# A change to a kernel

A Trainium2 kernel in raw Bass. Each change is traced through the code before it is run; then its result is given, and at the end why.

## The inputs

From the reference program:

~~~python
kernel_name = 'mk_conv_attn_hybrid_d2_conv_nchw96_f8f633'
~~~

The reference program's inputs, by name, type and shape:

~~~text
x: float32 [8, 96, 64, 64]
L0_conv_ln1_g: float32 [96]
L0_conv_ln1_b: float32 [96]
L0_conv_skip_scale: float32 [96]
L0_conv_ln2_g: float32 [96]
L0_conv_ln2_b: float32 [96]
L0_conv_skip_scale2: float32 [96]
L0_conv_in_proj_w: float32 [384, 96]
L0_conv_conv2d_w: float32 [192, 1, 3, 3]
L0_conv_conv2d_b: float32 [192]
L0_conv_x_proj_w: float32 [4, 38, 192]
L0_conv_dt_projs_w: float32 [4, 192, 6]
L0_conv_dt_projs_b: float32 [4, 192]
L0_conv_A_logs: float32 [768, 16]
L0_conv_Ds: float32 [768]
L0_conv_out_norm_g: float32 [192]
L0_conv_out_norm_b: float32 [192]
L0_conv_out_proj_w: float32 [96, 192]
L0_conv_cab_w1: float32 [32, 96, 3, 3]
L0_conv_cab_b1: float32 [32]
L0_conv_cab_w2: float32 [96, 32, 3, 3]
L0_conv_cab_b2: float32 [96]
L0_conv_ca_w1: float32 [3, 96, 1, 1]
L0_conv_ca_b1: float32 [3]
L0_conv_ca_w2: float32 [96, 3, 1, 1]
L0_conv_ca_b2: float32 [96]
L1_attn_Wqkv: float32 [96, 288]
L1_attn_bqkv: float32 [288]
L1_attn_Wff: float32 [96, 96]
L1_attn_bff: float32 [96]
L1_ffn_W1: float32 [384, 96]
L1_ffn_b1: float32 [384]
L1_ffn_W2: float32 [96, 384]
L1_ffn_b2: float32 [96]
~~~

## The kernel

This version passes the check below. Parts that the changes do not touch are left out, as marked.

~~~python
import concourse.bass as bass
import numpy as np
from concourse import mybir
from contextlib import ExitStack
F32 = mybir.dt.float32
BF16 = mybir.dt.bfloat16
F16 = mybir.dt.float16
F8 = mybir.dt.float8e5
ALU = mybir.AluOpType
ACT = mybir.ActivationFunctionType
AX_X = mybir.AxisListType.X
NB, C, H, W = 8, 96, 64, 64
L = H * W
DI = 2 * C
DA = 128
DR = DI - DA
NS = 16
# ... lines 18 to 21 left out
PIECE = DT0 + 2 * RANK
# ... lines 23 to 30 left out
CH = 512
NCH = L // CH
RPC = CH // W
SC = 1024
NSC = L // SC
PAD = W + 2
CRR = 16
# ... lines 38 to 43 left out
BRING = 2
# ... lines 45 to 47 left out
POOLED = (2, 5, 7, 10, 13, 15)
# ... lines 49 to 54 left out
def column_map():
    at, cols = 0, {}
# ... lines 57 to 63 left out
    ):
        cols[name] = (at, shape)
        at += int(np.prod(shape))
    return cols, at
def phase_columns():
    at, cols = 0, {}
    for name, shape in (("w_in", (512,)), ("w_x3", (NDIR, 3, XR3)), ("cab1", (3, C)), ("cab2", (3, C))):
        cols[name] = (at, shape)
        at += int(np.prod(shape))
    return cols, at
def setup_columns():
    at, cols = 0, {}
    for name, shape in (("conv_w", (9,)), ("a_log", (6, NS)), ("ds", (2, NDIR)), ("dt_w", (8, 128)), ("sel", (2, NS)), ("w1_t", (HID,)), ("w2_t", (MT, C))):
        cols[name] = (at, shape)
        at += int(np.prod(shape))
    return cols, at
def build(nc, x, weights, phase_weights, setup_weights, out, gate_dram, gn_dram):
    bc_dram = nc.dram_tensor("bc", (NDIR, 2, NS, L), F32, kind="Internal").ap()
    cols, n_cols = column_map()
# ... lines 83 to 86 left out
    def put(name, shape, dt):
        size = int(np.prod(shape[1:])) * (4 if dt == F32 else 2 if dt in (BF16, F16) else 1)
        t = nc.alloc_sbuf_tensor_at(name, shape, dt, offset=place[0])
        place[0] += (size + 31) // 32 * 32
        return t
    wt = put("wt", [128, n_cols], F32)
    conv_w = put("conv_w", [128, 9], F32)
    d_diag = put("d_diag", [128, 2, 128], F32)
# ... lines 95 to 100 stand in the diff
    b1_q8 = put("b1_q8", [128, MT], F8)
    b2_q8 = put("b2_q8", [C, 1], F8)
    b1_q = put("b1_q", [128, MT], F32)
    b2_q = put("b2_q", [C, 1], F32)
    carry = put("carry", [128, NS], F32)
# ... lines 106 to 115 left out
    def col(name, p=128, i=None):
        first, shape = cols[name]
        ap = wt[0:p, first:first + int(np.prod(shape))]
        if len(shape) == 2:
            ap = ap.rearrange("p (a b) -> p a b", a=shape[0])
        if len(shape) == 3:
            ap = ap.rearrange("p (a b c) -> p a b c", a=shape[0], b=shape[1])
        return ap if i is None else ap[:, i:i + 1]
    def phase_col(t, name, p=128):
        first, shape = pcols[name]
        first -= post_col if first >= post_col else x3_col if first >= x3_col else 0
        ap = t[0:p, first:first + int(np.prod(shape))]
# ... lines 128 to 132 left out
    def scol(t, name, p=128):
        first, shape = scols[name]
# ... lines 135 to 149 left out
    ua = big("ua", 0)
    ur = big("ur", KB16)
# ... lines 152 to 156 left out
    hi, mid, low = ([at(f"{n}{i}", [PIECE, L], BF16, o) for i, o in enumerate(where)]
                    for n, where in (("hi", (B1, 4 * KB16)), ("mid", (B1 + HALF, 4 * KB16 + HALF)),
                                     ("low", (C0 + 512 + 4096, 5 * KB16))))
    ya = big("ya", 4 * KB16)
    yr = big("yr", 5 * KB16)
    KB4 = SC * 4
    scan_place = iter(range(B0, B0 + 64 * KB4, KB4))
    def scan_buf(name, ring=None):
        first = [next(scan_place) for _ in range(ring or 1)][0]
# ... lines 166 to 169 left out
    yrc = big("yrc", 0, DR)
    sqa = big("sqa", KB16)
    sqr = big("sqr", 2 * KB16, DR)
    rs = big("rs", 3 * KB16)
    gate_a2 = big("gate_a2", B0)
    gate_r2 = big("gate_r2", B1, DR)
    gn_2 = big("gn_2", B2, C)
    x1 = big("x1", KB16, C)
    cen2 = big("cen2", 2 * KB16, C)
    sq2 = big("sq2", 3 * KB16, C)
    rs2 = big("rs2", 0, C)
# ... lines 181 to 187 left out
    x2 = x1
# ... lines 189 to 207 left out
    with ExitStack() as ctx:
        ps2 = [ctx.enter_context(nc.psum_tensor(f"ps{i}", [128, SC], F32)) for i in range(4)]
        ps = [[t[:, s * CH:(s + 1) * CH] for s in range(SLOTS)] for t in ps2]
        names = """w_loaded w_in_loaded post_w_loaded setup_act setup_dve setup_pool setup_d
        x_nat_in x_tok_in gn_stats gn_dve mean_mm gn_mm gn_act scales_ready x_turned gn_scaled gn_ready
        ln1_mean_mm ln1_centered ln1_squared ln1_var_mm ln1_log ln1_rsqrt ln1_unit ln1_ready pads_zero
        xi_mm xi_out xr_mm xr_out za_mm za_out zr_mm zr_out gn_stored gates_ready gates_stored
        conv_mm u_ready conv_r ur_ready xp_mm xp_hi xp_out xp_rest xp_mid xp_low
        parts_zero bc_stored parts_in
# ... lines 217 to 223 stand in the diff
        t1_mean_mm t1_centered t1_squared t1_var_mm t1_log t1_rsqrt tn_ready tn_one kv_mm kv_copied kvt_mm
        kvt_out m_mm m_out f_mm f_out attn_mm x3_ready
        t2_mean_mm t2_centered t2_squared t2_var_mm t2_log t2_rsqrt q1_ready h_mm h_half h_biased h_quant
        y_mm y_half y_biased y_ready stored""".split()
        S = {n: ctx.enter_context(nc.semaphore(n)) for n in names}
# ... lines 229 to 236 left out
        with nc.Block() as block:
            @block.sync
            def _(sp):
                sp.dma_start(wt[:, :], weights).then_inc(S["w_loaded"], 16)
# ... lines 241 to 245 left out
            def _(act):
                act.wait_ge(S["w_loaded"], 64 + 16 * GROUPS)
                nc.scalar.activation(a_neg[:, :, :], scol(setup, "a_log"), ACT.Exp).then_inc(S["setup_act"], 1)
            @block.vector
# ... lines 250 to 255 stand in the diff
                src = scol(setup, "dt_w", XR3)
                nc.vector.tensor_copy(dt_w[:, 0, :, :], src).then_inc(S["setup_dve"], 1)
                dve.wait_ge(S["setup_dve"], 1)
                nc.vector.tensor_tensor(dt_r[:, :, :], src, dt_w[:, 0, :, :], ALU.subtract).then_inc(S["setup_dve"], 1)
# ... lines 260 to 263 left out
                nc.vector.tensor_reduce(d_sum[:, :], scol(setup, "ds"), AX_X, ALU.add).then_inc(S["setup_d"], 1)
                dve.wait_ge(S["setup_d"], 1)
                for i in range(2):
                    nc.vector.tensor_scalar(d_diag[:, i, :], col("ident"), d_sum[:, i:i + 1], None, ALU.mult)
# ... lines 268 to 275 left out
                nc.vector.tensor_scalar(a_neg[:, :, :], a_neg[:, :, :], -1.0, None, ALU.mult)
                dve.wait_ge(S["setup_pool"], 1)
                w3 = phase_col(w_x3_sb, "w_x3")
                for g in range(2):
                    for order in range(2):
                        for i, src, lo_p, hi_p in ((order, order, 0, 128),
                                                   (2 + order, 2, DR * order, DR * order + DR)):
                            for to, st, first, count in ((NS * g, 2 * g, 3 * NS * order, NS),
                                                         (C_ROW + NS * g, 2 * g + 1, 3 * NS * order, NS),
                                                         (DT0 + RANK * g, 2 * g + order, 6 * NS, RANK)):
                                nc.vector.tensor_copy(w_xp[lo_p:hi_p, i, to:to + count],
                                                      w3[lo_p:hi_p, st, src, first:first + count])
# ... lines 288 to 293 left out
        def sl(j):
            return slice(j * CH, (j + 1) * CH) if isinstance(j, int) else bass.ds(j * CH, CH)
        def rows(j, by=0):
            return slice(j * RPC + by, j * RPC + by + RPC) if isinstance(j, int) else bass.ds(j * RPC + by, RPC)
        def rc(ap):
            return ap.rearrange("p (r w) -> p r w", w=W)
        def staggered(*stages):
            for t in range(NCH + max(lag for lag, _ in stages)):
                for lag, stage in sorted(stages, key=lambda s: -s[0]):
                    if 0 <= t - lag < NCH:
                        stage(t - lag)
        def wait_free(eng, freed, j, slots=1):
            if j >= slots:
                eng.wait_ge(freed, j - slots + 1)
        def ln_sum(pe, j, src, ready, bank, freed, done):
            pe.wait_ge(ready, j + 1)
            wait_free(pe, freed, j)
            pe.matmul(bank[0:C, :], col("ones_c", C), src[0:C, sl(j)], start=True, stop=True).then_inc(done, 1)
        def ln_center(dve, j, src, bank, mean_mm, cen, centered):
            dve.wait_ge(mean_mm, j + 1)
            dve.tensor_tensor(cen[:, sl(j)], src[0:C, sl(j)], bank[0:C, :], ALU.subtract).then_inc(centered, 1)
        def ln_square(act, j, cen, centered, sq, squared):
            act.wait_ge(centered, j + 1)
            act.activation(sq[:, sl(j)], cen[:, sl(j)], ACT.Square).then_inc(squared, 1)
        def ln_root(act, j, bank, var_mm, root, logged, done, p=C):
            act.wait_ge(var_mm, j + 1)
            act.activation(root[:, sl(j)], bank[0:p, :], ACT.Ln, bias=col("eps", p)).then_inc(logged, 1)
            act.wait_ge(logged, j + 1)
            act.activation(root[:, sl(j)], root[:, sl(j)], ACT.Exp, scale=-0.5).then_inc(done, 1)
        def ln_unit(dve, j, cen, root, rooted, unit, done):
            dve.wait_ge(rooted, j + 1)
            dve.tensor_tensor(unit[0:C, sl(j)], cen[:, sl(j)], root[:, sl(j)], ALU.mult).then_inc(done, 1)
        def prep_a(img):
            bank = dict(zip(("turn0", "turn1", "mean", "za", "var", "zr", "xi", "xr"), sum(ps, [])))
            with nc.Block() as block:
                @block.sync
                def _(sp):
                    sp.dma_start(w_in_sb[:, :], phase_weights[:, 0:x3_col]).then_inc(S["w_in_loaded"], 16)
                    sp.wait_ge(S["gn_ready"], NCH)
# ... lines 333 to 338 left out
                        pool.tensor_tensor(conv_diag[:, t, :], col("ident"), conv_w[:, t:t + 1].broadcast_to([128, 128]),
                                           ALU.mult)
                @block.scalar
                def _(act):
                    ln_exp_tables(act)
                    act.wait_ge(S["gn_mm"], 1)
                    act.activation(gn_small[:, 0:32], bank["xr"][0:C, 32:64], ACT.Ln,
                                   bias=col("eps", C)).then_inc(S["gn_act"], 1)
# ... lines 347 to 349 left out
                    def affine(j):
                        act.wait_ge(S["ln1_unit"], j + 1)
                        act.activation(cen1[:, sl(j)], cen1[:, sl(j)], ACT.Identity, bias=col("ln1", C, 1),
                                       scale=col("ln1", C, 0)).then_inc(S["ln1_ready"], 1)
                    def z_out(j):
                        act.wait_ge(S["za_mm"], j + 1)
                        act.copy(gate_a[:, sl(j)], bank["za"]).then_inc(S["za_out"], 1)
                        act.wait_ge(S["zr_mm"], j + 1)
                        act.copy(gate_r[:, sl(j)], bank["zr"][0:DR, :]).then_inc(S["zr_out"], 1)
# ... lines 359 to 363 left out
                def _(dve):
                    for j in range(NCH):
                        dve.bn_stats(rs1[:, 8 * j:8 * j + 6], x_nat[:, sl(j)]).then_inc(S["gn_stats"], 1)
                    dve.wait_ge(S["gn_stats"], NCH)
# ... lines 368 to 373 left out
                    dve.scalar_tensor_tensor(rs1[:, 67:68], rs1[:, 66:67], rs1[:, 66:67], rs1[:, 65:66],
                                             ALU.mult, ALU.add).then_inc(S["gn_dve"], 1)
# ... lines 376 to 379 left out
                    dve.scalar_tensor_tensor(gn_small[:, 32:64], bank["xr"][0:C, 0:32], -1.0, gn_small[:, 0:32],
                                             ALU.mult, ALU.mult).then_inc(S["scales_ready"], 1)
                    dve.wait_ge(S["scales_ready"], 1)
                    def normalise(j):
                        four = lambda ap: ap.rearrange("p (g t) -> p g t", g=4)
                        scale = gn_small[:, 4 * j:4 * j + 4].unsqueeze(2).broadcast_to([C, 4, 128])
# ... lines 386 to 405 left out
                def _(pe):
# ... lines 407 to 416 left out
                    def turn(j):
                        wait_free(pe, S["gn_scaled"], j, 2)
                        for q in range(4):
                            mm = pe.transpose(bank[f"turn{j % 2}"][0:C, q * 128:(q + 1) * 128], x_tok[:, 4 * j + q, :],
# ... lines 421 to 446 left out
        def prep_b():
            xp_bank = [ps[2 + i // SLOTS][i % SLOTS] for i in range(2 * SLOTS)]
            with nc.Block() as block:
# ... lines 450 to 484 left out
                def _(pe):
# ... lines 486 to 496 left out
                    for i in range(2 * NCH):
# ... lines 498 to 504 left out
                        else:
                            by_col = ua[:, :].rearrange("p (h w) -> p w h", w=W)[:, rows(j), :]
# ... lines 507 to 510 left out
                def _(act):
                    act.sem_inc(S["u_ready"], SLOTS)
                    with act.Fori(0, NCH // SLOTS) as pair_of:
# ... lines 514 to 523 left out
                        act.activation(ur[0:DR, part], conv_acc[0:DR, part], ACT.Silu,
                                       bias=col("conv_b", 128, 1)[0:DR, :])
                        turned = ur[DR:128, :].rearrange("p (w h) -> p h w", h=H)[:, bass.ds(pair_of * CRR, CRR), :]
                        act.activation(turned, rc(conv_acc[DR:128, part]), ACT.Silu,
                                       bias=col("conv_b", 128, 1)[DR:128, :]).then_inc(S["ur_ready"], 1)
                    def take(i):
# ... lines 530 to 535 left out
                        act.copy(xf, xp_bank[i % (2 * SLOTS)][0:XROWS, :]).then_inc(S["xp_out"], 1)
                    def middle(i):
                        o, j = divmod(i, NCH)
                        act.wait_ge(S["xp_rest"], i + 1)
                        act.copy(mid[o][:, sl(j)], rest[:, i % SLOTS, :]).then_inc(S["xp_mid"], 1)
# ... lines 541 to 546 left out
                def _(dve):
                    with dve.Fori(0, CONVR) as j:
                        acc = rc(conv_acc[:, bass.ds(j * CRC, CRC)])
                        for t in range(9):
                            tap = pad[1][:, bass.ds(j * CRR + t // 3, CRR), t % 3:t % 3 + W]
                            weight = col("conv_wr")[:, t:t + 1]
                            if t == 0:
                                dve.tensor_scalar(acc, tap, weight, None, ALU.mult).then_inc(S["conv_r"], 1)
# ... lines 555 to 576 left out
        def scan():
            pb, pc, py = ps2[0:2], ps2[2], ps2[3]
            def chunk_at(T, c):
                return c if T < 3 else NSC - 1 - c
            def span(first, n):
                return slice(first, first + n)
            def chunk(t, T, at):
                if T % 3 == 1:
                    return t[:, :].rearrange("p (h w) -> p w h", w=W)[:, span(at * (SC // H), SC // H), :]
                return t[:, span(at * SC, SC)]
            def like(t, T):
                return t.rearrange("p (w h) -> p w h", h=H) if T % 3 == 1 else t
# ... lines 589 to 602 left out
            with nc.Block() as block:
                @block.sync
                def _(sp):
                    def spread_row(T, at, kind, n, dst, landed):
                        if T % 3 < 2:
                            sp.dma_start(dst, bc_dram[2 * (T // 3) + kind, T % 3, n:n + 1, span(at * SC, SC)]
                                         .broadcast_to([128, SC])).then_inc(S[landed], 16)
                        else:
                            for h in range(2):
                                sp.dma_start(dst[DR * h:DR * h + DR, :],
                                             bc_dram[2 * (T // 3) + kind, h, n:n + 1, span(at * SC, SC)]
                                             .broadcast_to([DR, SC])).then_inc(S[landed], 16)
# ... lines 615 to 630 left out
                    def late(i):
                        if i < 4:
                            to_rows(sp, 1, 1, i // 2, i % 2).then_inc(S["bc_stored"], 16)
                        else:
                            p = (i - 4) // 4
                            which = to_parts if i % 2 == 0 else to_parts_dt
                            which(sp, 1, p, i // 2 % 2, (hi, mid, low)[p]).then_inc(S["parts_in"], 16)
# ... lines 638 to 644 left out
                def _(pe):
                    pe.sem_inc(S["summed"], CREDIT)
                    def spread(T, at, bank, n):
                        first = (0, 128, 64)[T % 3]
                        own = slice(0, 3 * NS) if T == 0 else slice(0, XR3)
                        for q in range(2):
                            mm = pe.matmul(bank[:, q * CH:(q + 1) * CH], sel[own, n, first:first + 128],
                                           part_cols(at, 2 * (T // 3), q, own), start=True, stop=True)
                        return mm
                    def pre_dt(T, at):
# ... lines 655 to 657 left out
                        for q in range(2):
                            for i, (k, w) in enumerate(ways):
                                for p in range(3):
                                    mm = pe.matmul(pc[:, q * CH:(q + 1) * CH], dt_w[own, p, w, :],
                                                   part_cols(at, k, q, own), start=(i == 0 and p == 0),
                                                   stop=(i == len(ways) - 1 and p == 2))
                        mm.then_inc(S["pre_mm"], 1)
                    def add_up(g, n):
                        if n == 0:
                            pe.wait_ge(S["y_taken"], g + CREDIT)
                        pe.wait_ge(S["weighted"], g * NS + n + 1 + CREDIT)
                        for q in range(2):
                            mm = pe.matmul(py[:, q * CH:(q + 1) * CH], col("ident"),
                                           state[:, slot(g, n), q * CH:(q + 1) * CH],
                                           start=(n == 0), stop=False)
                        mm.then_inc(S["summed"], 1)
# ... lines 674 to 683 stand in the diff
                                mm = pe.matmul(o, d_diag[:, T // 2, :] if T in (0, 2) else col("ident"),
                                               old[:, sl(2 * at + q)], start=False, stop=True)
                        return mm
                    def steps(T, c, previous, following):
                        g = c + T * NSC
                        at = chunk_at(T, c)
                        for n in range(NS):
# ... lines 691 to 693 left out
                            for m in SUMS_AT[n]:
                                if n >= OWN_FROM:
                                    add_up(g, m)
                                elif previous:
# ... lines 698 to 710 left out
                def _(act):
                    ln_exp_tables(act)
                    for q in ("carried", "y_taken"):
                        act.sem_inc(S[q], CREDIT)
                    def take_y(T, at, g):
                        if g == 0:
# ... lines 717 to 723 stand in the diff
                        act.copy(carry[:, n:n + 1], state[:, slot(g, n), last:last + 1]).then_inc(S["carried"], 1)
                    def softplus_abs(T, g):
                        bias = col("dt_b", 128, T)
                        act.wait_ge(S["pre_mm"], g + 1)
                        act.activation(zexp[:, :], pc[:, :], ACT.Abs, bias=bias).then_inc(S["dt_abs"], 1)
                    def softplus_relu(T, g):
                        act.activation(relu_v[:, :], pc[:, :], ACT.Relu, bias=col("dt_b", 128, T))\
                           .then_inc(S["dt_relu"], 1)
                    def softplus_exp(g):
                        act.wait_ge(S["dt_abs"], g + 1)
                        act.activation(zexp[:, :], zexp[:, :], ACT.Exp, scale=-1.0).then_inc(S["dt_exp"], 1)
                    def softplus_one(g):
                        act.wait_ge(S["dt_exp"], g + 1)
                        act.wait_ge(S["dt_relu"], g + 1)
                        act.activation(pc[:, :], zexp[:, :], ACT.Identity, bias=col("one")).then_inc(S["dt_one"], 1)
                    def softplus_ln(g):
                        act.wait_ge(S["dt_low"], g + 1)
                        act.activation(zexp[:, :], zexp[:, :], ACT.Ln, bias=col("one")).then_inc(S["dt_ln"], 1)
                    def delta_out(g):
                        act.wait_ge(S["du_ready"], g + 1)
                        act.wait_ge(S["decayed"], g * NS)
                        act.copy(delta[:, :], pc[:, :]).then_inc(S["delta_ready"], 1)
                    def steps(T, c, previous, following):
                        g = c + T * NSC
                        for n in range(NS):
# ... lines 749 to 751 left out
                            act.activation(pb[n % 2][:, :] if n in POOLED else decay[:, n % 2, :], delta[:, :], ACT.Exp,
                                           scale=a_neg[:, T, n:n + 1]).then_inc(S["decayed"], 1)
# ... lines 754 to 777 left out
                    act.copy(delta[:, :], pc[:, :]).then_inc(S["delta_ready"], 1)
# ... lines 779 to 782 left out
                def _(dve):
# ... lines 784 to 793 left out
                    def softplus_sum(g):
                        dve.wait_ge(S["dt_high"], g + 1)
                        dve.wait_ge(S["dt_ln"], g + 1)
                        dve.tensor_tensor(pc[:, :], zexp[:, :], pc[:, :], ALU.add).then_inc(S["delta_sum"], 1)
# ... lines 798 to 840 left out
                    dve.tensor_tensor(du[:, :], pc[:, :], u_of(0, 0), ALU.mult).then_inc(S["du_ready"], 1)
                    each_chunk(steps)
                @block.gpsimd
                def _(pool):
                    pool.sem_inc(S["weighted"], CREDIT)
                    pool.sem_inc(S["dbu_pooled"], CREDIT)
                    def times_b(T, c, i):
# ... lines 848 to 850 left out
                        last = POOLED[i - BRING] if i >= BRING else POOLED[i - BRING] - NS
                        pool.wait_ge(S["scanned"], g * NS + last + 1 + CREDIT)
                        pool.tensor_tensor(dbu[:, i % BRING, :], b_sb[:, i % BRING, :], du[:, :], ALU.mult)\
                            .then_inc(S["dbu_pooled"], 1)
                    def steps(T, c, previous, following):
                        g = c + T * NSC
                        for n in range(NS):
# ... lines 858 to 861 left out
                            pool.tensor_tensor(state[:, slot(g, n), :], state[:, slot(g, n), :], c_sb[:, n % CRING, :],
                                               ALU.mult).then_inc(S["weighted"], 1)
                    each_chunk(steps)
        def post_a(img):
            bank = dict(zip(("yr", "on_mean", "on_var", "out", "ln2_mean", "ln2_var", "cab1_0", "cab1_1"),
                            sum(ps, [])))
            with nc.Block() as block:
                @block.sync
                def _(sp):
                    sp.dma_start(gate_a2[:, :], gate_dram[0:DA, :]).then_inc(S["back_in"], 16)
                    sp.dma_start(gate_r2[:, :], gate_dram[DA:DI, :]).then_inc(S["back_in"], 16)
                    sp.dma_start(gn_2[:, :], gn_dram).then_inc(S["back_in"], 16)
                    sp.dma_start(post_w[:, :], phase_weights[:, post_col:n_pcols]).then_inc(S["post_w_loaded"], 16)
                    sp.wait_ge(S["x1_ready"], NCH)
# ... lines 876 to 894 stand in the diff
                        pe.matmul(bank["out"][0:C, :], col("w_out")[:, 0, :], ya[:, sl(j)], start=True, stop=False)
# ... lines 896 to 909 stand in the diff
                    def cab1(j):
                        pe.wait_ge(S["ln2_ready"], min(j + 2, NCH))
                        wait_free(pe, S["sides_out"], j, 2)
                        for t in range(3):
                            mm = pe.matmul(bank[f"cab1_{j % 2}"][0:C, :], phase_col(post_w, "cab1", C)[:, t, :],
                                           cpad[:, rows(j, t), :], start=(t == 0), stop=(t == 2))
                        mm.then_inc(S["cab1_mm"], 1)
# ... lines 917 to 922 left out
                    def cab2(j):
                        pe.wait_ge(S["gelu_out"], min(j + 2, NCH))
                        wait_free(pe, S["cb_out"], j, 2)
                        for t in range(3):
                            mm = pe.matmul(ps[0][j % 2][0:C, :], phase_col(post_w, "cab2", C)[:, t, :],
                                           hs[:, rows(j, t), :], start=(t == 0), stop=(t == 2))
                        mm.then_inc(S["cab2_mm"], 1)
                    staggered((0, cab1), (1, cab1_sum), (3, cab2))
                    pe.wait_ge(S["pooled"], NCH + 1)
# ... lines 932 to 937 left out
                def _(act):
                    ln_exp_tables(act)
                    def yr_copy(j):
                        act.wait_ge(S["yr_mm"], j + 1)
                        act.copy(yrc[:, sl(j)], bank["yr"][0:DR, :]).then_inc(S["yr_copied"], 1)
                    def on_square(j):
# ... lines 944 to 967 stand in the diff
                        for i in range(3):
                            dst, src = (slice(1, W), slice(0, W - 1)) if i == 0 else \
                                (slice(0, W), slice(0, W)) if i == 1 else (slice(0, W - 1), slice(1, W))
                            last = act.activation(hs[32 * i:32 * i + 32, rows(j, 1), dst],
                                                  rc(ps[2][j % 2][32 * i:32 * i + 32, :])[:, :, src],
                                                  ACT.Gelu, bias=col("cab1_b")[32 * i:32 * i + 32, :])
                        last.then_inc(S["gelu_out"], 1)
                    def cab2_out(j):
                        act.wait_ge(S["cab2_mm"], j + 1)
                        act.activation(cb[:, sl(j)], ps[0][j % 2][0:C, :], ACT.Identity,
                                       bias=col("cab2_b", C)).then_inc(S["cb_out"], 1)
                    staggered((1, gelu), (3, cab2_out))
                    act.wait_ge(S["ca1_mm"], 1)
                    act.activation(small[0:SQ3, 17:18], ps[1][0][0:SQ3, 0:1], ACT.Relu, bias=col("ca1_b", SQ3),
                                   scale=1.0 / L).then_inc(S["ca1_out"], 1)
                    act.wait_ge(S["ca2_mm"], 1)
                    act.activation(small[0:C, 18:19], ps[1][1][0:C, 0:1], ACT.Sigmoid,
# ... lines 985 to 990 stand in the diff
                    pool.memset(hs[:, :, :], 0.0).then_inc(S["hs_zero"], 1)
                @block.vector
                def _(dve):
# ... lines 994 to 1021 stand in the diff
                                                 ALU.mult, ALU.add).then_inc(S["x1_skipped"], 1)
                    dve.wait_ge(S["ln2_var_mm"], NCH)
                    side_rows = side[:, :].rearrange("p (r w) -> p r w", w=W)
                    dve.memset(side_rows[0:32, :, 0:1], 0.0).then_inc(S["side_zero"], 1)
                    dve.memset(side_rows[64:96, :, W - 1:W], 0.0).then_inc(S["side_zero"], 1)
                    def sides(j):
                        dve.wait_ge(S["cab1_mm"], j + 1)
                        for i in range(3):
                            dst, src = (slice(1, W), slice(0, W - 1)) if i == 0 else \
                                (slice(0, W), slice(0, W)) if i == 1 else (slice(0, W - 1), slice(1, W))
                            last = dve.tensor_copy(rc(side[32 * i:32 * i + 32, sl(j)])[:, :, dst],
                                                   rc(bank[f"cab1_{j % 2}"][32 * i:32 * i + 32, :])[:, :, src])
                        last.then_inc(S["sides_out"], 1)
                    def pool_sum(j):
                        dve.wait_ge(S["cb_out"], j + 1)
                        dve.tensor_reduce(small[0:C, 20 + j:21 + j], cb[:, sl(j)], AX_X, ALU.add)\
                           .then_inc(S["pooled"], 1)
                    staggered((0, sides), (4, pool_sum))
                    dve.wait_ge(S["pooled"], NCH)
                    dve.tensor_reduce(small[0:C, 16:17], small[0:C, 20:20 + NCH], AX_X, ALU.add)\
                       .then_inc(S["pooled"], 1)
        def post_b(img, b):
            bank = dict(zip(("t1_mean", "t1_var", "kv0", "kv1", "kvt", "m", "f"), sum(ps, [])))
            bank.update(zip(("attn", "t2_mean", "t2_var", "y", "h0", "h1", "h2"), sum(ps, [])))
            with nc.Block() as block:
# ... lines 1047 to 1057 left out
                def _(pe):
                    def kv_proj(j):
                        pe.wait_ge(S["tn_ready"], j + 1)
                        for i in (2 * j, 2 * j + 1):
                            wait_free(pe, S["kv_copied"], i, 2)
                            for q in range(2):
                                t = 2 * i + q
                                mm = pe.matmul(bank[f"kv{i % 2}"][:, q * 2 * C:(q + 1) * 2 * C],
                                               tn[:, t * 128:(t + 1) * 128], col("w_kv", C + 1),
                                               start=True, stop=True)
                            mm.then_inc(S["kv_mm"], 1)
                    def kv_sum(j):
                        pe.wait_ge(S["kv_copied"], 2 * j + 2)
                        for t in range(4 * j, 4 * j + 4):
                            mm = pe.matmul(bank["kvt"][0:C, 0:C], kv[:, t, C:2 * C], kv[:, t, 0:C],
                                           start=(t == 0), stop=(t == GROUPS - 1))
                        if j == NCH - 1:
                            mm.then_inc(S["kvt_mm"], 1)
# ... lines 1076 to 1098 left out
                    def back(j):
                        pe.wait_ge(S["h_quant"], j + 1)
                        wait_free(pe, S["y_half"], j)
                        for m in range(MT):
                            mm = pe.matmul(bank["y"][0:C, :], w2_q[:, m, :], h8[:, j % 2, m, :],
                                           start=(m == 0), stop=(m == MT - 1))
                        mm.then_inc(S["y_mm"], 1)
# ... lines 1106 to 1112 left out
                def _(act):
# ... lines 1114 to 1125 left out
                    act.copy(m_sb[:, :], bank["m"][0:C, 0:C]).then_inc(S["m_out"], 1)
                    def half(j):
                        if j >= 2:
                            act.wait_ge(S["h_biased"], j - 1)
                        for m in range(MT):
                            act.wait_ge(S["h_mm"], j * MT + m + 1)
                            act.copy(h16[:, j % 2, m, :], bank[f"h{m}"]).then_inc(S["h_half"], 1)
# ... lines 1133 to 1138 left out
                    def y_half(j):
# ... lines 1140 to 1142 left out
                        act.copy(y16[:, j % 2, :], bank["y"][0:C, :]).then_inc(S["y_half"], 1)
# ... lines 1144 to 1151 left out
                def _(dve):
                    def weigh(j):
                        if j == 0:
                            dve.wait_ge(S["ca_ready"], 1)
                            dve.wait_ge(S["x1_skipped"], NCH)
                        dve.scalar_tensor_tensor(x1[:, sl(j)], cb[:, sl(j)], small[0:C, 18:19], x1[:, sl(j)],
                                                 ALU.mult, ALU.add).then_inc(S["x2_ready"], 1)
# ... lines 1159 to 1178 left out
                    def bias_relu(j):
                        if j >= 2:
                            dve.wait_ge(S["h_quant"], j - 1)
                        for m in range(MT):
                            dve.wait_ge(S["h_half"], j * MT + m + 1)
                            last = dve.tensor_scalar(h16b[:, j % 2, m, :], h16[:, j % 2, m, :], b1_q[:, m:m + 1],
# ... lines 1185 to 1212 left out
    cols, n = column_map()
    scols, sn = setup_columns()
    pcols, pn = phase_columns()
    wt = _np.zeros((128, n), _np.float32)
    wp = _np.zeros((128, pn), _np.float32)
    ws = _np.zeros((128, sn), _np.float32)
    def put(name, value, p0=0):
        t, (first, shape) = (wt, cols[name]) if name in cols else (wp, pcols[name]) if name in pcols else \
            (ws, scols[name])
        value = _np.asarray(value)
        t[p0:p0 + value.shape[0], first:first + int(_np.prod(shape))] = value.reshape(value.shape[0], -1)
# ... lines 1224 to 1242 left out
        T, TR = 3 * (k // 2) + k % 2, 3 * (k // 2) + 2
# ... lines 1244 to 1262 left out
    on = _np.zeros((128, 2, 2), _np.float32)
# ... lines 1264 to 1312 left out
    wt, wp, ws = pack(inputs)
# ... lines 1314 to 1321 left out
~~~

## The check

Each version is built for the chip and then run in the instruction-level simulator with its race detector on. The run must end, and the outputs must be finite and agree with the reference within bounds. A version can fail by a data race, a semaphore race, a deadlock, NaN or inf, wrong values, a read of memory that it has not written, or a refusal by the build. The simulator fills memory that was never written with NaN and refuses most reads of bytes that still belong to an earlier tile.

## Change 1, to the kernel above

~~~diff
--- before.py
+++ after.py
@@ -95,6 +95,8 @@
     sel = put("sel", [XR3, NS, 2 * 128], BF16)
     dt_w = put("dt_w", [XR3, 3, 8, 128], BF16)
     a_neg = put("a_neg", [128, 6, NS], F32)
+    fold_w = put("fold_w", [128, 128], F32)
+    halves = put("halves", [128, 2, 128], F32)
     d_sum = put("d_sum", [128, 2], F32)
     w1_q = put("w1_q", [C, HID], F8)
     w2_q = put("w2_q", [128, MT, C], F8)
@@ -217,7 +219,7 @@
         pre_mm dt_abs dt_relu dt_exp dt_one dt_ln dt_low dt_high delta_sum delta_ready du_ready
         b_mm decayed dbu_ready dbu_pooled scanned carried weighted summed y_summed y_taken
         c_in_0 c_in_1 c_in_2 c_in_3 b_in_0 b_in_1
-        back_in yr_mm yr_copied on_mean_mm on_centered on_squared on_var_mm on_log on_rsqrt on_unit on_affine
+        back_in yr_mm yr_copied on_mean_mm on_centered on_squared sq_added on_var_mm on_log on_rsqrt on_unit
         gated out_mm x1_ready ln2_mean_mm ln2_centered ln2_squared ln2_var_mm ln2_log ln2_rsqrt ln2_unit
         cpad_zero side_zero ln2_ready hs_zero cab1_mm sides_out side_mm gelu_out cab2_mm cb_out pooled ca1_mm ca1_out ca2_mm ca_ready
         x_back x1_skipped x2_ready
@@ -250,6 +252,12 @@
             def _(dve):
                 dve.wait_ge(S["w_loaded"], 64 + 16 * GROUPS)
                 nc.vector.tensor_copy(conv_w[:, :], scol(setup, "conv_w"))
+                low, up = col("ident")[:, 0:DR], col("ident")[:, DR:128]
+                nc.vector.tensor_tensor(fold_w[:, 0:DR], low, up, ALU.add)
+                nc.vector.tensor_tensor(fold_w[:, DR:128], low, up, ALU.add)
+                nc.vector.memset(halves[:, :, :], 0.0)
+                for i in range(2):
+                    nc.vector.tensor_copy(halves[DR * i:DR * i + DR, i, :], col("ident")[DR * i:DR * i + DR, :])
                 for half in range(2):
                     nc.vector.tensor_copy(sel[:, :, half * 128:half * 128 + 128],
                                           scol(setup, "sel", XR3)[:, half, :].unsqueeze(2).broadcast_to([XR3, NS, 128]))
@@ -674,10 +682,14 @@
                         if n == NS - 1:
                             add_y(g // NSC, chunk_at(g // NSC, g % NSC)).then_inc(S["y_summed"], 1)
                     def add_y(T, at):
-                        old = (ua, None, ur, ya, None, yr)[T]
+                        old = (ua, None, ur, ya, None, None)[T]
                         for q in range(2):
                             o = py[:, q * CH:(q + 1) * CH]
-                            if T % 3 == 1:
+                            if T == 5:
+                                by_col = yr[:, :].rearrange("p (h w) -> p w h", w=W)[:, rows(2 * at + q), :]
+                                pe.matmul(o, halves[:, 0, :], yr[:, sl(2 * at + q)], start=False, stop=False)
+                                mm = pe.matmul(rc(o), halves[:, 1, :], by_col, start=False, stop=True)
+                            elif T % 3 == 1:
                                 by_col = ya[:, :].rearrange("p (h w) -> p w h", w=W)[:, rows(2 * at + q), :]
                                 mm = pe.matmul(rc(o), col("ident"), by_col, start=False, stop=True)
                             else:
@@ -717,7 +729,14 @@
                             act.wait_ge(S["parts_in"], 24 * 16)
                             act.wait_ge(S["bc_stored"], 12 * 16)
                         act.wait_ge(S["y_summed"], g + 1)
-                        act.copy(chunk(yr if T % 3 == 2 else ya, T, at), like(py[:, :], T)).then_inc(S["y_taken"], 1)
+                        if T % 3 == 2:
+                            by_col = yr[DR:128, :].rearrange("p (h w) -> p w h", w=W)
+                            act.copy(yr[0:DR, span(at * SC, SC)], py[0:DR, :])
+                            last = act.copy(by_col[:, span(at * (SC // H), SC // H), :],
+                                            py[DR:128, :].rearrange("p (w h) -> p w h", h=H))
+                        else:
+                            last = act.copy(chunk(ya, T, at), like(py[:, :], T))
+                        last.then_inc(S["y_taken"], 1)
                     def carry_on(T, g, n):
                         last = SC - 1 if T < 3 else 0
                         act.wait_ge(S["scanned"], g * NS + n + 1 + CREDIT)
@@ -876,19 +895,18 @@
                     sp.dma_start(x_nat2[:, :], img(xv)).then_inc(S["x_back"], 16)
                 @block.tensor
                 def _(pe):
-                    first = cols["ident"][0] + DR
-                    hi_ = wt[:, first:first + 128]
                     def fold(j):
-                        turned = yr[:, :].rearrange("p (w h) -> p h w", h=H)[:, rows(j), :]
-                        wait_free(pe, S["yr_copied"], j)
-                        pe.matmul(bank["yr"], col("ident"), yr[:, sl(j)], start=True, stop=False)
-                        pe.matmul(rc(bank["yr"]), hi_, turned, start=False, stop=True).then_inc(S["yr_mm"], 1)
-                    def sum_192(j, a, r, name, ready, freed, done):
-                        pe.wait_ge(ready, j + 1)
-                        wait_free(pe, freed, j)
-                        pe.matmul(bank[name], col("ones_di"), a[:, sl(j)], start=True, stop=False)
-                        pe.matmul(bank[name], col("ones_di", DR), r[:, sl(j)],
-                                  start=False, stop=True).then_inc(done, 1)
+                        wait_free(pe, S["on_centered"], j)
+                        pe.matmul(bank["yr"], fold_w[:, :], yr[:, sl(j)], start=True, stop=True)\
+                          .then_inc(S["yr_mm"], 1)
+                        pe.matmul(bank["on_mean"], col("ones_di"), ya[:, sl(j)], start=True, stop=False)
+                        pe.matmul(bank["on_mean"], col("ones_di"), yr[:, sl(j)], start=False, stop=True)\
+                          .then_inc(S["on_mean_mm"], 1)
+                    def var_192(j):
+                        pe.wait_ge(S["sq_added"], j + 1)
+                        wait_free(pe, S["on_log"], j)
+                        pe.matmul(bank["on_var"], col("ones_di"), sqa[:, sl(j)], start=True, stop=True)\
+                          .then_inc(S["on_var_mm"], 1)
                     def out_proj(j):
                         pe.wait_ge(S["gated"], j + 1)
                         wait_free(pe, S["x1_ready"], j)
@@ -896,14 +914,11 @@
                         pe.matmul(bank["out"][0:C, :], col("w_out", DR)[:, 1, :], yrc[:, sl(j)],
                                   start=False, stop=True).then_inc(S["out_mm"], 1)
                     staggered((0, fold),
-                              (1, lambda j: sum_192(j, ya, yrc, "on_mean", S["yr_copied"], S["on_centered"],
-                                                    S["on_mean_mm"])),
-                              (2, lambda j: sum_192(j, sqa, sqr, "on_var", S["on_squared"], S["on_log"],
-                                                    S["on_var_mm"])),
-                              (4, out_proj),
-                              (5, lambda j: ln_sum(pe, j, x1, S["x1_ready"], bank["ln2_mean"], S["ln2_centered"],
+                              (1, var_192),
+                              (3, out_proj),
+                              (4, lambda j: ln_sum(pe, j, x1, S["x1_ready"], bank["ln2_mean"], S["ln2_centered"],
                                                    S["ln2_mean_mm"])),
-                              (6, lambda j: ln_sum(pe, j, sq2, S["ln2_squared"], bank["ln2_var"], S["ln2_log"],
+                              (5, lambda j: ln_sum(pe, j, sq2, S["ln2_squared"], bank["ln2_var"], S["ln2_log"],
                                                    S["ln2_var_mm"])))
                     pe.wait_ge(S["post_w_loaded"], 16)
                     pe.wait_ge(S["cpad_zero"], 2)
@@ -944,24 +959,17 @@
                         act.wait_ge(S["on_centered"], j + 1)
                         act.activation(sqa[:, sl(j)], ya[:, sl(j)], ACT.Square)
                         act.activation(sqr[:, sl(j)], yrc[:, sl(j)], ACT.Square).then_inc(S["on_squared"], 1)
-                    def on_affine(j):
-                        act.wait_ge(S["on_unit"], j + 1)
-                        act.activation(ya[:, sl(j)], ya[:, sl(j)], ACT.Identity, bias=col("on")[:, 0, 1:2],
-                                       scale=col("on")[:, 0, 0:1])
-                        act.activation(yrc[:, sl(j)], yrc[:, sl(j)], ACT.Identity, bias=col("on", DR)[:, 1, 1:2],
-                                       scale=col("on", DR)[:, 1, 0:1]).then_inc(S["on_affine"], 1)
                     def ln2_affine(j):
                         act.wait_ge(S["ln2_unit"], j + 1)
                         act.activation(cpad[:, rows(j, 1), :], rc(cen2[:, sl(j)]), ACT.Identity,
                                        bias=col("ln2", C, 1), scale=col("ln2", C, 0)).then_inc(S["ln2_ready"], 1)
-                    staggered((0, yr_copy), (1, on_square),
-                              (2, lambda j: ln_root(act, j, bank["on_var"], S["on_var_mm"], rs, S["on_log"],
+                    staggered((0, yr_copy), (0, on_square),
+                              (1, lambda j: ln_root(act, j, bank["on_var"], S["on_var_mm"], rs, S["on_log"],
                                                     S["on_rsqrt"], 128)),
-                              (3, on_affine),
-                              (5, lambda j: ln_square(act, j, cen2, S["ln2_centered"], sq2, S["ln2_squared"])),
-                              (6, lambda j: ln_root(act, j, bank["ln2_var"], S["ln2_var_mm"], rs2, S["ln2_log"],
+                              (4, lambda j: ln_square(act, j, cen2, S["ln2_centered"], sq2, S["ln2_squared"])),
+                              (5, lambda j: ln_root(act, j, bank["ln2_var"], S["ln2_var_mm"], rs2, S["ln2_log"],
                                                     S["ln2_rsqrt"])),
-                              (7, ln2_affine))
+                              (6, ln2_affine))
                     act.wait_ge(S["hs_zero"], 1)
                     def gelu(j):
                         act.wait_ge(S["side_mm"], j + 1)
@@ -985,6 +993,10 @@
                                    bias=col("ca2_b", C)).then_inc(S["ca_ready"], 1)
                 @block.gpsimd
                 def _(pool):
+                    for j in range(NCH):
+                        pool.wait_ge(S["on_squared"], j + 1)
+                        pool.tensor_tensor(sqa[0:DR, sl(j)], sqa[0:DR, sl(j)], sqr[:, sl(j)], ALU.add)\
+                            .then_inc(S["sq_added"], 1)
                     pool.wait_ge(S["gated"], NCH)
                     pool.memset(cpad[:, 0:1, :], 0.0).then_inc(S["cpad_zero"], 1)
                     pool.memset(cpad[:, H + 1:H + 2, :], 0.0).then_inc(S["cpad_zero"], 1)
@@ -994,28 +1006,32 @@
                     def on_center(j):
                         dve.wait_ge(S["on_mean_mm"], j + 1)
                         dve.tensor_tensor(ya[:, sl(j)], ya[:, sl(j)], bank["on_mean"], ALU.subtract)
+                        dve.wait_ge(S["yr_copied"], j + 1)
                         dve.tensor_tensor(yrc[:, sl(j)], yrc[:, sl(j)], bank["on_mean"][0:DR, :], ALU.subtract)\
                            .then_inc(S["on_centered"], 1)
                     def on_unit(j):
                         dve.wait_ge(S["on_rsqrt"], j + 1)
-                        dve.tensor_tensor(ya[:, sl(j)], ya[:, sl(j)], rs[:, sl(j)], ALU.mult)
-                        dve.tensor_tensor(yrc[:, sl(j)], yrc[:, sl(j)], rs[0:DR, sl(j)], ALU.mult)\
-                           .then_inc(S["on_unit"], 1)
+                        dve.scalar_tensor_tensor(ya[:, sl(j)], ya[:, sl(j)], col("on")[:, 0, 0:1], rs[:, sl(j)],
+                                                 ALU.mult, ALU.mult).then_inc(S["on_unit"], 1)
+                        dve.scalar_tensor_tensor(yrc[:, sl(j)], yrc[:, sl(j)], col("on", DR)[:, 1, 0:1],
+                                                 rs[0:DR, sl(j)], ALU.mult, ALU.mult).then_inc(S["on_unit"], 1)
                     def gate(j):
                         if j == 0:
                             dve.wait_ge(S["back_in"], 48)
-                        dve.wait_ge(S["on_affine"], j + 1)
-                        dve.tensor_tensor(ya[:, sl(j)], ya[:, sl(j)], gate_a2[:, sl(j)], ALU.mult)
-                        dve.tensor_tensor(yrc[:, sl(j)], yrc[:, sl(j)], gate_r2[:, sl(j)], ALU.mult)\
-                           .then_inc(S["gated"], 1)
+                        dve.wait_ge(S["on_unit"], 2 * j + 1)
+                        dve.scalar_tensor_tensor(ya[:, sl(j)], ya[:, sl(j)], col("on")[:, 0, 1:2], gate_a2[:, sl(j)],
+                                                 ALU.add, ALU.mult)
+                        dve.wait_ge(S["on_unit"], 2 * j + 2)
+                        dve.scalar_tensor_tensor(yrc[:, sl(j)], yrc[:, sl(j)], col("on", DR)[:, 1, 1:2],
+                                                 gate_r2[:, sl(j)], ALU.add, ALU.mult).then_inc(S["gated"], 1)
                     def skip(j):
                         dve.wait_ge(S["out_mm"], j + 1)
                         dve.scalar_tensor_tensor(x1[:, sl(j)], gn_2[:, sl(j)], col("skip", C), bank["out"][0:C, :],
                                                  ALU.mult, ALU.add).then_inc(S["x1_ready"], 1)
-                    staggered((1, on_center), (3, on_unit), (3, gate), (4, skip),
-                              (5, lambda j: ln_center(dve, j, x1, bank["ln2_mean"], S["ln2_mean_mm"], cen2,
+                    staggered((0, on_center), (2, on_unit), (2, gate), (3, skip),
+                              (4, lambda j: ln_center(dve, j, x1, bank["ln2_mean"], S["ln2_mean_mm"], cen2,
                                                       S["ln2_centered"])),
-                              (7, lambda j: ln_unit(dve, j, cen2, rs2, S["ln2_rsqrt"], cen2, S["ln2_unit"])))
+                              (6, lambda j: ln_unit(dve, j, cen2, rs2, S["ln2_rsqrt"], cen2, S["ln2_unit"])))
                     dve.wait_ge(S["x_back"], 16)
                     with dve.Fori(0, NCH) as j:
                         dve.scalar_tensor_tensor(x1[:, sl(j)], x1[:, sl(j)], col("skip2", C), x_nat2[:, sl(j)],
~~~

### Trace

1. The diff, hunk by hunk:
   - `put` adds `fold_w` [128,128] F32 (512 B) and `halves` [128,2,128] F32 (1024 B).
   - Names: `on_affine` out, `sq_added` in.
   - Setup DVE: builds both constants from `col("ident")`.
   - Scan PE `add_y`: T=5 uses two `halves` matmuls into `py`.
   - Scan ACT `take_y`: T%3==2 is split into two copies into `yr`.
   - post_a PE: fold plus mean merged, `var_192`, lags 0,1,3,4,5.
   - post_a ACT: `on_affine` removed, lags 0,0,1,4,5,6.
   - post_a Pool: new add into `sqa[0:DR]`.
   - post_a DVE: extra `yr_copied` wait, fused `on_unit` and `gate`, lags 0,2,2,3,4,6.

2. Space and semaphores. Growth is 1536 B per partition; the base of the big areas is on left-out lines, so no total can be formed. The semaphore count is unchanged, one out and one in. All printed waits on `on_affine` (in `gate`) are removed with it.

3. Setup constants. `low` is columns 0..63 of the identity and `up` 64..127, so `fold_w[k,m]` is 1 for k=m or k=m+64, and again for columns 64..127. `low` and `up` start at partition 0, inside `wt`, after `wait_ge(S["w_loaded"], ...)`. `halves[0:64,0,:]` gets identity rows 0..63, `halves[64:128,1,:]` rows 64..127, and the rest is 0. The name `low` becomes local to this function; any use of the outer list `low` in it would be on left-out lines.

4. Is the memset followed by copies into the same bytes unordered? Both are on the VectorE queue, with no wait between them. This is write after write; no instruction reads the bytes there. The Trainium skill's "VectorE: DVE Perf Modes" calls the queue's read after write unsafe without a semaphore; it records no write-after-write failure. ScalarE/VectorE/GpSimdE queues are strict FIFO by the PSUM page. By the hold model of that VectorE page, the i=1 copy starts in quadrant 2 while the memset started in quadrant 0, so it is held until the memset is done. The i=0 copy is not held: its output starts in quadrant 0 as the memset's did. The memset streams 256 elements and touches the first 128 first, so its tail falls on elements 128..255, which this copy does not write. The values are therefore right. Whether the detector wants a wait for this pair cannot be closed by a printed line; it remains a residual risk. The readers are in a later Block.

5. `take_y` at T=2, at=0. Rows 0..63 go to `yr[0:64,0:1024]`. Rows 64..127 of `py` are in w*64+h order, since `ur[DR:128]` was written through `"p (w h) -> p h w"`. They are written through `"p (h w) -> p w h"` at w 0..15, all h: shape [64,16,64] on both sides. At at=3, w is 48..63. After four chunks both halves are complete, in natural order. One increment rides on the later ACT copy; the earlier one is ahead in the same FIFO.

6. `add_y` at T=5, first chunk g=20, at=3, q=0. Matmul 1 reads `yr[:, 3072:3584]` with `halves[:,0,:]`: output rows 0..63 add `yr` low, rows 64..127 add 0 times the high rows. Could 0 meet NaN? T=2 wrote all of `yr[64:128]`, so those values are finite. Matmul 2 reads w columns `rows(6)` = 48..55, all h, shape [128,8,64], and `rc(o)` is [128,8,64]. It adds only high rows, in w*64+h order, matching `py`. For q=1 the columns are 56..63.

7. Does an earlier T=5 write spoil a later read? Chunk at=3 overwrote low columns 3072..4095 and high w 48..63. Chunk at=2 needs low 2048..3071 and high w 32..47, so the needed data are intact. Matmul 1 does read high bytes at positions 2048..3071 that include w 48..63, already updated, but with weight 0. Is that touch ordered? `add_up(g,0)` has `pe.wait_ge(S["y_taken"], g + CREDIT)`, so take g-1 is done; take g waits for `y_summed` at g+1. For g=21, the at=3 take is complete before the matmuls and the next write comes after them. It closes both ways. The last chunk g=23, at=0, has the same pair of waits.

8. Does `yr` overlap other data? `low[1]` stands at `5 * KB16`; `take_y` at g==0 waits for `parts_in` 24*16 before any write to `ya` or `yr`. This closes.

9. post_a PE fold(j). `yr` is now natural in both halves, so `fold_w` gives yr[m]+yr[m+64] in rows 0..63. The mean adds `ones_di` over `ya` and over all 128 rows of `yr`, equal to the sum over 64 folded rows. j=0: no wait. j=1: `on_centered` >= 1. May bank `yr` still be being read by `yr_copy(0)`? `on_centered` 1 is raised by the DVE op behind `dve.wait_ge(S["yr_copied"], j + 1)`, so the copy is over. Banks: `yr` is `ps[0][0]`, `on_mean` is `ps[0][1]`, so ACT reading the first while PE writes the second does not collide.

10. `on_center(j)`: the in-place `ya` write follows `on_mean_mm`, which the last matmul raises after both matmuls read their inputs. `yrc` is read after `yr_copied`. ACT squares both after `on_centered`. Pool waits `on_squared` j+1, then adds `sqr` into `sqa[0:64]`; all operands are SBUF, start partition 0, shape [64,512]. Pool reads bytes written by ACT, not by an earlier Pool instruction, so the warning about cores is not met. PE waits `sq_added` j+1. Rows 64..127 of `sqa` come from ACT, ordered through the same chain. The variance is the sum over 192 values.

11. Reuse of areas. `x1` lies on `sqa`, `cen2` on `sqr`, `sq2` on `rs`, `rs2` on `yrc`, chunk by chunk. `skip(j)` writes `x1` after out_mm(j), after gated(j), after on_rsqrt(j), after on_var_mm(j), after sq_added(j). So Pool and PE have finished with `sqa` and `sqr` at j. `rs2` at j comes after out_proj(j) read `yrc`. This closes.

12. `on_unit` counts: j=0 gives 1 and 2; gate(0) waits 1, then 2. j=3 gives 7 and 8, waits 7 and 8; j=7 gives 15 and 16. Both have lag 2 and the sort is stable, so on_unit precedes gate. Values: (y·scale·rs + bias)·gate, as before.

13. Deadlock? Deepest stage first. At t=0: PE fold(0); ACT yr_copy(0), then on_square(0); DVE on_center(0) needs only these first two. The sort keeps yr_copy ahead of on_square, so the ACT and DVE waits do not cross. At t=6: PE ln2_var(1), ln_sum(2), out(3), var(5), fold(6). ln2_var(1) needs ACT square(1) at t=5; ln_sum(2) needs skip(2) at DVE t=5; out(3) needs gate(3) at DVE t=5; var(5) needs on_square(5) at ACT t=5; fold(6) needs on_center(5) at DVE t=5. DVE t=6: unit(0) needs root2(0) at ACT t=5; ln_center(2) and skip(3) need PE t=6 stages that do not wait on them; on_unit(4) needs ACT root(4) at t=5; on_center(6) needs fold(6) and yr_copy(6). ACT t=6: affine(0) needs DVE unit(0); root2(1), square(2) and root(5) need earlier stages of PE or DVE at t=6. No cycle. Tail trips only drop stages. Pool runs its eight adds before waiting `gated` NCH, and needs only `on_squared`.

14. Weighing. No fault is established. The riskiest new access is the T=5 read of all 128 rows of `yr` beside ACT's column writes; `pe.wait_ge(S["y_taken"], g + CREDIT)` closes it. Left open are the unwaited memset-copy pair in setup and the unseen space total. The forecast is that the version passes.

Verdict before the run: it passes the check (chance of passing: 77 in 100).

### Result

The version failed with a data race.

~~~text
RaceCondition: Single-core race (core 0)
WRITE(halves_56) without proper synchronization with prior op WRITE(halves_56) which is DVE instruction #4, but this WRITE is only synchronized with DVE instructions through #0.
Prior Instruction I-176 : DVE Memset out=[dt.float32@halves_56_set:[[256, 128], [1, 256]]] mode=Const constant=0 
Current Instruction I-177 : DVE TensorCopy out=[dt.float32@halves_56_set:[[256, 64], [1, 128]]] in=[dt.float32@wt_49_set+807:[[1483, 64], [1, 128]]] 
~~~

## Trying a fix

Step 4 left this pair open: memset I-176 is VectorE instruction 4, and the i=0 copy I-177 rewrites 64 partitions by 128 elements of `halves`, synchronized only through 0. The i=1 copy repeats it. Zeroing only the two blocks no copy writes removes both overlaps without a semaphore.

~~~diff
--- before.py
+++ after.py
@@ -256,6 +256,6 @@
                 nc.vector.tensor_tensor(fold_w[:, 0:DR], low, up, ALU.add)
                 nc.vector.tensor_tensor(fold_w[:, DR:128], low, up, ALU.add)
-                nc.vector.memset(halves[:, :, :], 0.0)
                 for i in range(2):
+                    nc.vector.memset(halves[DR * (1 - i):DR * (1 - i) + DR, i, :], 0.0)
                     nc.vector.tensor_copy(halves[DR * i:DR * i + DR, i, :], col("ident")[DR * i:DR * i + DR, :])
                 for half in range(2):
~~~

With `DR` 64, the memsets cover rows 64..127 of block 0 and rows 0..63 of block 1, and the copies cover the other two quarters. Every element is written exactly once, so no pair remains to order. No semaphore count or space changes. The race stopped the run in setup, so the scan and `post_a` changes are still untested; the self-waits on `on_unit` and the new lags carry most of the remaining risk. A pass is more likely than not. Chance of passing: 84 in 100.

The patched version passed the check.

The run confirms that four disjoint quarters of `halves` clear the race, and the check passes with the rest of the change in place; the patched version was not run on a chip. The patch cures the fault: no two setup writes to `halves` overlap any longer. It gives up no part of the change and adds no wait, only one more memset instruction. The printed code shows no second place with this slip.

## Why change 1 failed

The rule that decides the case comes from the message: two overlapping writes on the VectorE queue need a wait or an explicit drain between them, since the check does not accept queue order as completion. Before the change there was nothing to protect, because `halves` and its memset did not exist.

Harm on a chip is unclear. The Trainium skill's "VectorE: DVE Perf Modes" measures an unsynchronized read after write as unsafe, which is another kind of pair. Its hold model does not hold the i=0 copy. Streaming order makes damage unlikely.

The trace in hindsight. Step 4 went wrong. It found the exact pair, then wrote "The values are therefore right" and left the checker's view as "a residual risk". It weighed the chip's likely values where the check weighs declared order.

The printed code pointed the other way. The same setup block puts `dve.wait_ge(S["setup_dve"], 1)` between two VectorE instructions sharing `dt_w`, and `dve.wait_ge(S["setup_d"], 1)` before `d_sum` is read. Those pairs are read after write, but they show that queue order alone is not relied on. The memset carries no increment, and no wait stands before the copy. That the readers are in a later Block does nothing for two writes inside this one.

Step 14 then wrote "No fault is established" and called the `yr` read the riskiest new access, although it listed the memset pair as left open. The patched version passes with that `yr` read unchanged.

To carry over. When two writes on the VectorE queue may touch the same bytes, as when a change clears a whole SBUF tensor and then fills part of it, check that a wait or an explicit drain orders the two writes or that their regions are disjoint; the race detector flags the unordered overlap even when the final values would likely be right.
